# Rescheduling of the MLP stages and the PSUM ring in the pipelined DLRM tower: one table read moved, bank map changed, waits split

A Trainium2 kernel in raw Bass, reviewed for correctness before it was run.

## The reference

~~~python
import numpy as np
import jax
import jax.numpy as jnp
def _softmax(x, axis=-1):
    return jax.nn.softmax(x, axis=axis)
def _gelu(x):
    return jax.nn.gelu(x, approximate=True)
def _silu(x):
    return jax.nn.silu(x)
def _sigmoid(x):
    return jax.nn.sigmoid(x)
def _layernorm(x, axis=-1, eps=1e-05):
    m = jnp.mean(x, axis=axis, keepdims=True)
    v = jnp.var(x, axis=axis, keepdims=True)
    return (x - m) / jnp.sqrt(v + eps)
def _scatter_add(tgt, idx, src, axis=0):
    return tgt.at[idx].add(src)
def _segment_sum(src, seg, n):
    return jax.ops.segment_sum(src, seg, n)
kernel_name = 'mk_dlrm_tower_d1_rec_r8_1f0086'
def setup_inputs(seed: int=0):
    np.random.seed(seed)
    _w = jnp.asarray
    def _rec_inputs():
        import jax
        import jax.numpy as jnp
        _tk = jax.random.key(seed)
        ids = jnp.stack([jax.random.randint(jax.random.fold_in(_tk, 200 + f), (2048,), 0, v, jnp.int32) for f, v in enumerate([1000, 1250, 1250, 1250, 1250, 1250, 12500, 1250, 12500, 12500, 125000, 12500, 1250, 1250, 1250, 12500, 1250, 12500, 12500, 1250, 1000, 1000, 12500, 1250, 1250, 1000])], axis=1)
        tbl_0 = 0.05 * jax.random.normal(jax.random.fold_in(_tk, 500 + 0), (1000, 128), jnp.float32)
        tbl_1 = 0.05 * jax.random.normal(jax.random.fold_in(_tk, 500 + 1), (1250, 128), jnp.float32)
        tbl_2 = 0.05 * jax.random.normal(jax.random.fold_in(_tk, 500 + 2), (1250, 128), jnp.float32)
        tbl_3 = 0.05 * jax.random.normal(jax.random.fold_in(_tk, 500 + 3), (1250, 128), jnp.float32)
        tbl_4 = 0.05 * jax.random.normal(jax.random.fold_in(_tk, 500 + 4), (1250, 128), jnp.float32)
        tbl_5 = 0.05 * jax.random.normal(jax.random.fold_in(_tk, 500 + 5), (1250, 128), jnp.float32)
        tbl_6 = 0.05 * jax.random.normal(jax.random.fold_in(_tk, 500 + 6), (12500, 128), jnp.float32)
        tbl_7 = 0.05 * jax.random.normal(jax.random.fold_in(_tk, 500 + 7), (1250, 128), jnp.float32)
        tbl_8 = 0.05 * jax.random.normal(jax.random.fold_in(_tk, 500 + 8), (12500, 128), jnp.float32)
        tbl_9 = 0.05 * jax.random.normal(jax.random.fold_in(_tk, 500 + 9), (12500, 128), jnp.float32)
        tbl_10 = 0.05 * jax.random.normal(jax.random.fold_in(_tk, 500 + 10), (125000, 128), jnp.float32)
        tbl_11 = 0.05 * jax.random.normal(jax.random.fold_in(_tk, 500 + 11), (12500, 128), jnp.float32)
        tbl_12 = 0.05 * jax.random.normal(jax.random.fold_in(_tk, 500 + 12), (1250, 128), jnp.float32)
        tbl_13 = 0.05 * jax.random.normal(jax.random.fold_in(_tk, 500 + 13), (1250, 128), jnp.float32)
        tbl_14 = 0.05 * jax.random.normal(jax.random.fold_in(_tk, 500 + 14), (1250, 128), jnp.float32)
        tbl_15 = 0.05 * jax.random.normal(jax.random.fold_in(_tk, 500 + 15), (12500, 128), jnp.float32)
        tbl_16 = 0.05 * jax.random.normal(jax.random.fold_in(_tk, 500 + 16), (1250, 128), jnp.float32)
        tbl_17 = 0.05 * jax.random.normal(jax.random.fold_in(_tk, 500 + 17), (12500, 128), jnp.float32)
        tbl_18 = 0.05 * jax.random.normal(jax.random.fold_in(_tk, 500 + 18), (12500, 128), jnp.float32)
        tbl_19 = 0.05 * jax.random.normal(jax.random.fold_in(_tk, 500 + 19), (1250, 128), jnp.float32)
        tbl_20 = 0.05 * jax.random.normal(jax.random.fold_in(_tk, 500 + 20), (1000, 128), jnp.float32)
        tbl_21 = 0.05 * jax.random.normal(jax.random.fold_in(_tk, 500 + 21), (1000, 128), jnp.float32)
        tbl_22 = 0.05 * jax.random.normal(jax.random.fold_in(_tk, 500 + 22), (12500, 128), jnp.float32)
        tbl_23 = 0.05 * jax.random.normal(jax.random.fold_in(_tk, 500 + 23), (1250, 128), jnp.float32)
        tbl_24 = 0.05 * jax.random.normal(jax.random.fold_in(_tk, 500 + 24), (1250, 128), jnp.float32)
        tbl_25 = 0.05 * jax.random.normal(jax.random.fold_in(_tk, 500 + 25), (1000, 128), jnp.float32)
        _rk = jax.random.fold_in(_tk, 7)
        r_bottom_output = -0.000520686 + 1.00062 * jax.random.normal(jax.random.fold_in(_rk, 101), (2048, 128), jnp.float32)
        W_top1 = 0.0456912 * jax.random.normal(jax.random.fold_in(_tk, 801), (479, 512), jnp.float32)
        W_top2 = 0.0441942 * jax.random.normal(jax.random.fold_in(_tk, 802), (512, 256), jnp.float32)
        W_top3 = 0.0625 * jax.random.normal(jax.random.fold_in(_tk, 803), (256, 1), jnp.float32)
        b_top1 = jnp.zeros((512,), jnp.float32)
        b_top2 = jnp.zeros((256,), jnp.float32)
        return (r_bottom_output, ids, tbl_0, tbl_1, tbl_2, tbl_3, tbl_4, tbl_5, tbl_6, tbl_7, tbl_8, tbl_9, tbl_10, tbl_11, tbl_12, tbl_13, tbl_14, tbl_15, tbl_16, tbl_17, tbl_18, tbl_19, tbl_20, tbl_21, tbl_22, tbl_23, tbl_24, tbl_25, W_top1, b_top1, W_top2, b_top2, W_top3)
    r_bottom_output, ids, tbl_0, tbl_1, tbl_2, tbl_3, tbl_4, tbl_5, tbl_6, tbl_7, tbl_8, tbl_9, tbl_10, tbl_11, tbl_12, tbl_13, tbl_14, tbl_15, tbl_16, tbl_17, tbl_18, tbl_19, tbl_20, tbl_21, tbl_22, tbl_23, tbl_24, tbl_25, W_top1, b_top1, W_top2, b_top2, W_top3 = _rec_inputs()
    def _L0_rec_setup():
        import jax, jax.numpy as jnp
        import numpy as np
        NUM_FEATURES = 27
        _TRIU_I, _TRIU_J = np.triu_indices(NUM_FEATURES, k=1)
        key = jax.random.key(seed)
        k1, k2 = jax.random.split(key)
        bottom_output = jax.random.normal(k1, (2048, 128), dtype=jnp.float32)
        embeddings = jax.random.normal(k2, (2048, 26, 128), dtype=jnp.float32)
        return {'bottom_output': bottom_output, 'embeddings': embeddings}
    _L0_rec_all = _L0_rec_setup()
    _L0_rec_in = {k: v for k, v in _L0_rec_all.items() if k in ()}
    del _L0_rec_all
    return {'r_bottom_output': r_bottom_output, 'ids': ids, 'tbl_0': tbl_0, 'tbl_1': tbl_1, 'tbl_2': tbl_2, 'tbl_3': tbl_3, 'tbl_4': tbl_4, 'tbl_5': tbl_5, 'tbl_6': tbl_6, 'tbl_7': tbl_7, 'tbl_8': tbl_8, 'tbl_9': tbl_9, 'tbl_10': tbl_10, 'tbl_11': tbl_11, 'tbl_12': tbl_12, 'tbl_13': tbl_13, 'tbl_14': tbl_14, 'tbl_15': tbl_15, 'tbl_16': tbl_16, 'tbl_17': tbl_17, 'tbl_18': tbl_18, 'tbl_19': tbl_19, 'tbl_20': tbl_20, 'tbl_21': tbl_21, 'tbl_22': tbl_22, 'tbl_23': tbl_23, 'tbl_24': tbl_24, 'tbl_25': tbl_25, 'W_top1': W_top1, 'b_top1': b_top1, 'W_top2': W_top2, 'b_top2': b_top2, 'W_top3': W_top3}
def reference(r_bottom_output, ids, tbl_0, tbl_1, tbl_2, tbl_3, tbl_4, tbl_5, tbl_6, tbl_7, tbl_8, tbl_9, tbl_10, tbl_11, tbl_12, tbl_13, tbl_14, tbl_15, tbl_16, tbl_17, tbl_18, tbl_19, tbl_20, tbl_21, tbl_22, tbl_23, tbl_24, tbl_25, W_top1, b_top1, W_top2, b_top2, W_top3):
    import jax
    import jax.numpy as jnp
    def _L0_rec_ref(bottom_output, embeddings):
        import jax, jax.numpy as jnp
        import numpy as np
        NUM_FEATURES = 27
        _TRIU_I, _TRIU_J = np.triu_indices(NUM_FEATURES, k=1)
        all_emb = jnp.concatenate([bottom_output[:, None, :], embeddings], axis=1)
        gram = jnp.einsum('bfd,bgd->bfg', all_emb, all_emb)
        return gram[:, _TRIU_I, _TRIU_J]
    e = jnp.stack([tbl_0[ids[:, 0]], tbl_1[ids[:, 1]], tbl_2[ids[:, 2]], tbl_3[ids[:, 3]], tbl_4[ids[:, 4]], tbl_5[ids[:, 5]], tbl_6[ids[:, 6]], tbl_7[ids[:, 7]], tbl_8[ids[:, 8]], tbl_9[ids[:, 9]], tbl_10[ids[:, 10]], tbl_11[ids[:, 11]], tbl_12[ids[:, 12]], tbl_13[ids[:, 13]], tbl_14[ids[:, 14]], tbl_15[ids[:, 15]], tbl_16[ids[:, 16]], tbl_17[ids[:, 17]], tbl_18[ids[:, 18]], tbl_19[ids[:, 19]], tbl_20[ids[:, 20]], tbl_21[ids[:, 21]], tbl_22[ids[:, 22]], tbl_23[ids[:, 23]], tbl_24[ids[:, 24]], tbl_25[ids[:, 25]]], axis=1)
    z = _L0_rec_ref(r_bottom_output, e)
    z = z.reshape(z.shape[0], -1)
    h = jnp.concatenate([z, r_bottom_output], axis=1)
    h = jnp.maximum(h @ W_top1 + b_top1, 0.0)
    h = jnp.maximum(h @ W_top2 + b_top2, 0.0)
    y = h @ W_top3
    return y
_drawn_inputs = setup_inputs
def setup_inputs(seed=0):
    import zlib
    import numpy as np
    out = dict(_drawn_inputs(seed))
    spreads = {'b_top1': (0.0, 0.1), 'b_top2': (0.0, 0.1)}
    factors = {}
    for name, (base, spread) in spreads.items():
        noise = np.random.default_rng([zlib.crc32(name.encode()), seed]).standard_normal(out[name].shape)
        drawn = base * np.exp(spread * noise) if base else spread * noise
        out[name] = jnp.asarray(drawn.astype(out[name].dtype))
    for name, factor in factors.items():
        out[name] = (out[name] * factor).astype(out[name].dtype)
    return out
~~~

## The kernel before

This version passed the check below.

~~~python
import concourse.bass as bass
from concourse import mybir
from contextlib import ExitStack
BATCH = 2048
D = 128
N_TABLES = 26
N_FEAT = N_TABLES + 1
P = 128
TILES = BATCH // P
PAIR = 2
STEPS = TILES // PAIR
MB = PAIR * P
ROWS_PER_BLOCK = 125
ONE_HOT = {0: 1000, 20: 1000, 21: 1000, 25: 1000, 1: 1250, 2: 1250, 3: 1250}
OH = list(ONE_HOT)
OH_BLOCKS = [ONE_HOT[f] // ROWS_PER_BLOCK for f in OH]
MAX_BLOCKS = max(OH_BLOCKS)
OH_AT = [sum(OH_BLOCKS[:m]) for m in range(len(OH))]
BLOCK_KINDS = sorted(set(OH_BLOCKS))
GATHERED = [f for f in range(N_TABLES) if f not in ONE_HOT]
SLOTS = [-1] + GATHERED + OH
N_ROWS = 1 + len(GATHERED)
GROUP = 4
GROUPS = -(-N_ROWS // GROUP)
FPAD = 28
QUAD = 32
HALF = N_FEAT // 2
ROWS_PER_K = 9
KT = N_FEAT // ROWS_PER_K
KP = ROWS_PER_K * HALF
TROW = N_FEAT + HALF
H1, H2 = 512, 256
NT1, NT2 = H1 // P, H2 // P
AHEAD = [("A", m) for m in range(5)]
READ_AFTER = {1: [5], 3: [6]}
RING_T0 = [e for j in range(GROUPS) for e in [("T", 0, j)] + [("A", m) for m in READ_AFTER.get(j, [])]]
EARLY_T1 = GROUPS - 1
RING = (RING_T0 + [("T", 1, j) for j in range(EARLY_T1)] + [("P", 0)]
        + [("T", 1, j) for j in range(EARLY_T1, GROUPS)] + AHEAD[:1] + [("P", 1)] + AHEAD[1:])
ENTRIES = len(RING)
BANKS = 3
PASSES = STEPS + 1
assert ENTRIES == PAIR * GROUPS + PAIR + len(OH)
def group_features(j):
    return range(j * GROUP, min((j + 1) * GROUP, N_ROWS))
def group_gathers(j):
    return [f for f in group_features(j) if f > 0]
def bank_of(entry):
    return RING.index(entry) % BANKS
def filled(step, entry, last=False):
    if last and entry == ("P", 1):
        return filled(step, entry) - 1
    if isinstance(step, int) and step == 0 and entry in AHEAD:
        return AHEAD.index(entry) + 1
    body = step - 1 if entry in AHEAD else step
    return len(AHEAD) + ENTRIES * body + RING.index(entry) + 1
def freed(body, entry):
    i = RING.index(entry)
    before = i - BANKS
    if before < 0:
        if isinstance(body, int) and body == 0:
            return max([n + 1 for n, e in enumerate(AHEAD) if bank_of(e) == i], default=0)
        before = max(k for k in range(ENTRIES) if k % BANKS == i) - ENTRIES
    return len(AHEAD) + ENTRIES * body + before + 1
def dlrm_tower(nc, bottom, ids, oh_ids, tables, oh_tables, row_ids, w1_pairs, w1_bottom, b1, w2, b2, w3, y):
    fp32, fp32r = mybir.dt.float32, mybir.dt.float32r
    ACT = mybir.ActivationFunctionType
    ALU = mybir.AluOpType
    ctx = ExitStack()
    with ctx:
        def sb(name, shape, dt=fp32):
            return ctx.enter_context(nc.sbuf_tensor(name, shape, dt))
        def ps(name, shape):
            return ctx.enter_context(nc.psum_tensor(name, shape, fp32))
        def sem(name):
            return ctx.enter_context(nc.semaphore(name))
        NG = len(GATHERED)
        ids_sb = sb("ids_sb", [P, PAIR, NG], mybir.dt.uint32)
        emb = sb("emb", [P, PAIR, N_ROWS, D])
        embT = sb("embT", [D, PAIR, P, FPAD])
        gramT = sb("gramT", [P, PAIR, N_FEAT + 1, TROW])
        pairs = sb("pairs", [P, PAIR, KT * KP])
        pairsT = sb("pairsT", [KP, KT, PAIR, P])
        w1z_sb = sb("w1z_sb", [KP, KT, H1])
        w1b_sb = sb("w1b_sb", [D, H1])
        w2_sb = sb("w2_sb", [P, NT1, H2])
        w3_sb = sb("w3_sb", [P, NT2])
        b1_sb = sb("b1_sb", [P, NT1])
        b2_sb = sb("b2_sb", [P, NT2])
        h1_sb = sb("h1_sb", [P, NT1, MB])
        h2_sb = sb("h2_sb", [P, NT2, MB])
        y_sb = sb("y_sb", [1, STEPS, MB])
        ident = sb("ident", [P, P])
        oh_ids_sb = gramT[0:len(OH), :, :, :].rearrange("f s g c -> f (s g c)")[:, 0:BATCH].bitcast(mybir.dt.int32)
        oh_ids_f = sb("oh_ids_f", [len(OH), STEPS, MB], fp32r)
        pick = sb("pick", [len(OH), len(OH), ROWS_PER_BLOCK], fp32r)
        row_ids_sb = sb("row_ids_sb", [ROWS_PER_BLOCK, len(BLOCK_KINDS), MAX_BLOCKS])
        staged = [sb(f"staged{i}", [ROWS_PER_BLOCK, MAX_BLOCKS, D]) for i in range(2)]
        table_hi = sb("table_hi", [ROWS_PER_BLOCK, sum(OH_BLOCKS), D], fp32r)
        table_lo = sb("table_lo", [ROWS_PER_BLOCK, sum(OH_BLOCKS), D], fp32r)
        onehot = [sb(f"onehot{i}", [ROWS_PER_BLOCK, MAX_BLOCKS, MB], fp32r) for i in range(2)]
        ring = [ps(f"ring{i}", [P, GROUP, P]) for i in range(BANKS)]
        gram_ps = ps("gram_ps", [P, QUAD, QUAD])
        id_ps = ps("id_ps", [P, 512])
        mlp_ps = [ps(f"mlp_ps{i}", [P, 512]) for i in range(2)]
        s_ids = [sem(f"ids_loaded_{s}") for s in range(PAIR)]
        s_bot = [sem(f"bottom_loaded_{s}") for s in range(PAIR)]
        s_const = sem("row_ids_loaded")
        s_tab = [sem(f"table_staged_{i}") for i in range(2)]
        s_w = sem("weights_loaded")
        s_id0 = sem("ident_zeroed")
        s_ident = sem("ident_ready")
        s_gz = sem("gram_psum_zeroed")
        s_emb = [[sem(f"gathered_{s}_{j}") for j in range(GROUPS)] for s in range(PAIR)]
        s_pick = sem("pick_and_ids_ready")
        s_hi = sem("table_hi_ready")
        s_lo = sem("table_lo_ready")
        s_bc = sem("ids_broadcast")
        s_oh = sem("onehot_ready")
        s_fill = sem("ring_filled")
        s_free = sem("ring_copied_out")
        s_gram = sem("gram_done")
        s_gT = sem("gram_transposed")
        s_wrap = sem("gram_wrapped")
        s_pack = sem("pairs_packed")
        s_m1 = sem("h1_products")
        s_h1 = sem("h1_ready")
        s_m2 = sem("h2_products")
        s_h2 = sem("h2_ready")
        s_m3 = sem("y_product")
        s_y = sem("y_ready")
        s_out = sem("y_stored")
        def nth(step, m):
            return len(OH) * step + m + 1
        block = ctx.enter_context(nc.Block())
        @block.sync
        def _(sp):
            def load_tile(step, slot):
                t = step * PAIR + slot
                sp.dma_start(ids_sb[:, slot, :], ids[:, bass.ds(t, 1), :].rearrange("p t f -> p (t f)")).then_inc(s_ids[slot], 16)
                sp.dma_start(emb[:, slot, 0, :], bottom[bass.ds(t * P, P), :]).then_inc(s_bot[slot], 16)
            load_tile(0, 0)
            sp.dma_start(oh_ids_sb, oh_ids).then_inc(s_const, 16)
            sp.dma_start(row_ids_sb[:, :, :], row_ids).then_inc(s_const, 16)
            for m, n in enumerate(OH_BLOCKS):
                if m >= 2:
                    sp.wait_ge(s_hi, m - 1)
                    sp.wait_ge(s_lo, m - 1)
                sp.dma_start(staged[m % 2][:, 0:n, :], oh_tables[m].rearrange("(p n) d -> p n d", n=n)).then_inc(s_tab[m % 2], 16)
                if m == 0:
                    load_tile(0, 1)
            sp.dma_start(w1z_sb[:, :, :], w1_pairs.rearrange("(k p) n -> p k n", p=KP)).then_inc(s_w, 16)
            sp.dma_start(w1b_sb[:, :], w1_bottom).then_inc(s_w, 16)
            sp.dma_start(w2_sb[:, :, :], w2.rearrange("(k p) n -> p k n", p=P)).then_inc(s_w, 16)
            sp.dma_start(w3_sb[:, :], w3).then_inc(s_w, 16)
            sp.dma_start(b1_sb[:, :], b1).then_inc(s_w, 16)
            sp.dma_start(b2_sb[:, :], b2).then_inc(s_w, 16)
            with sp.Fori(1, STEPS) as step:
                for slot in range(PAIR):
                    sp.wait_ge(s_fill, filled(step - 1, ("T", slot, GROUPS - 1)))
                    load_tile(step, slot)
            sp.wait_ge(s_y, PASSES)
            sp.dma_start(y.rearrange("b o -> o b"), y_sb[:, :, :].rearrange("o s m -> o (s m)")).then_inc(s_out, 16)
            sp.wait_ge(s_out, 16)
        @block.gpsimd
        def _(pool):
            pool.memset(ident[:, :], 0.0).then_inc(s_id0, 1)
            pool.wait_ge(s_id0, 1)
            pool.affine_select(out=ident[:, :], in_=ident[:, :], compare_op=ALU.not_equal, fill=1.0,
                               base=0, pattern=[[-1, P]], channel_multiplier=1).then_inc(s_ident, 1)
            def gather(step, slot, wait):
                pool.wait_ge(s_ids[slot], 16 * (step + 1))
                for j in range(GROUPS):
                    if wait:
                        pool.wait_ge(s_fill, filled(step - 1, ("T", slot, j)))
                        pool.nop(nofuse=True)
                    for f in group_gathers(j):
                        pool.indirect_dma_start(
                            out=emb[:, slot, f, :], out_offset=None, in_=tables[f - 1],
                            in_offset=bass.IndirectOffsetOnAxis(ap=ids_sb[:, slot, f - 1:f], axis=0),
                        ).then_inc(s_emb[slot][j], 16)
            for slot in range(PAIR):
                gather(0, slot, False)
            with pool.Fori(1, STEPS) as step:
                for slot in range(PAIR):
                    gather(step, slot, True)
        @block.tensor
        def _(pe):
            def wait_bank(body, entry):
                n = freed(body, entry)
                if not (isinstance(n, int) and n == 0):
                    pe.wait_ge(s_free, n)
            def broadcast_ids(step, m):
                if not (isinstance(step, int) and nth(step, m) == 1):
                    pe.wait_ge(s_oh, nth(step, m) - 1)
                    pe.nop(nofuse=True)
                pe.matmul(id_ps[0:ROWS_PER_BLOCK, 0:MB], pick[:, m, :],
                          oh_ids_f[:, bass.ds(step, 1), :].rearrange("f s m -> f (s m)"),
                          start=True, stop=True).then_inc(s_bc, 1)
            def read_table(step, body, m, first=False):
                entry = ("A", m)
                pe.wait_ge(s_oh, nth(step, m))
                if first:
                    pe.wait_ge(s_lo, m + 1)
                    pe.wait_ge(s_hi, m + 1)
                if body is not None:
                    wait_bank(body, entry)
                out = ring[bank_of(entry)][:, 0:PAIR, :].rearrange("p s b -> p (s b)")
                n = OH_BLOCKS[m]
                for b in range(n):
                    for part in (table_hi, table_lo):
                        last = pe.matmul(out, part[:, OH_AT[m] + b, :], onehot[m % 2][:, b, :],
                                         start=(b == 0 and part is table_hi), stop=(b == n - 1 and part is table_lo))
                last.then_inc(s_fill, 1)
            def transpose_group(step, slot, j, first):
                entry = ("T", slot, j)
                if j == 0:
                    pe.wait_ge(s_bot[slot], 16 * (step + 1))
                pe.wait_ge(s_emb[slot][j], 16 * len(group_gathers(j)) * (step + 1))
                wait_bank(step, entry)
                for i, f in enumerate(group_features(j)):
                    last = pe.transpose(ring[bank_of(entry)][:, i, :], emb[:, slot, f, :], ident[:, :])
                last.then_inc(s_fill, 1)
            def gram(step, slot, first):
                pe.wait_ge(s_free, filled(step, RING_T0[-1] if slot == 0 else ("T", 1, GROUPS - 1)))
                if first and slot == 0:
                    pe.wait_ge(s_gz, 1)
                else:
                    pe.wait_ge(s_gT, step * PAIR + slot)
                for q in range(QUAD):
                    for s in range(P // QUAD):
                        e = embT[:, slot, s * QUAD + q, 0:N_FEAT]
                        last = pe.matmul(gram_ps[s * QUAD:s * QUAD + N_FEAT, q, 0:N_FEAT], e, e,
                                         start=True, stop=True)
                last.then_inc(s_gram, 1)
            def transpose_pairs(step, slot):
                entry = ("P", slot)
                pe.wait_ge(s_pack, step * PAIR + slot + 1)
                wait_bank(step, entry)
                for k in range(KT):
                    last = pe.transpose(ring[bank_of(entry)][0:KP, k, :], pairs[:, slot, k * KP:(k + 1) * KP], ident[:, :])
                last.then_inc(s_fill, 1)
            def h1_products(p, n, tiles):
                if n >= 2:
                    pe.wait_ge(s_h1, p * NT1 + n - 1)
                out = mlp_ps[n % 2][:, 0:P * len(tiles)]
                at = slice(tiles[0], tiles[-1] + 1)
                for k in range(KT):
                    pe.matmul(out, w1z_sb[:, k, n * P:(n + 1) * P],
                              pairsT[:, k, at, :].rearrange("p s b -> p (s b)"), start=(k == 0), stop=False)
                pe.matmul(out, w1b_sb[:, n * P:(n + 1) * P], embT[:, at, :, 0],
                          start=False, stop=True).then_inc(s_m1, 1)
            def h2_products(p, n, tiles):
                pe.wait_ge(s_h1, (p + 1) * NT1)
                for k in range(NT1):
                    last = pe.matmul(mlp_ps[n][:, 0:P * len(tiles)], w2_sb[:, k, n * P:(n + 1) * P],
                                     h1_sb[:, k, 0:P * len(tiles)], start=(k == 0), stop=(k == NT1 - 1))
                last.then_inc(s_m2, 1)
            def y_product(p, tiles):
                pe.wait_ge(s_h2, (p + 1) * NT2)
                for k in range(NT2):
                    last = pe.matmul(mlp_ps[0][0:1, 0:P * len(tiles)], w3_sb[:, k:k + 1],
                                     h2_sb[:, k, 0:P * len(tiles)], start=(k == 0), stop=(k == NT2 - 1))
                last.then_inc(s_m3, 1)
            def mlp(p, tile):
                pe.wait_ge(s_y, p)
                for n in range(NT1):
                    h1_products(p, n, [tile])
                for n in range(NT2):
                    h2_products(p, n, [tile])
                y_product(p, [tile])
            def read_ahead(step, m):
                broadcast_ids(step + 1, m + 1)
                read_table(step + 1, step, m)
            both = [0, 1]
            def first_tile(step, first, last):
                for entry in RING_T0:
                    if entry[0] == "T":
                        transpose_group(step, 0, entry[2], first)
                    else:
                        if entry[1] + 1 < len(OH):
                            broadcast_ids(step, entry[1] + 1)
                        read_table(step, step, entry[1], first)
                if not last:
                    broadcast_ids(step + 1, 0)
                if not first:
                    h2_products(step - 1, 1, both)
                gram(step, 0, first)
            def step_of(step, first):
                first_tile(step, first, False)
                for j in range(EARLY_T1):
                    transpose_group(step, 1, j, first)
                transpose_pairs(step, 0)
                for j in range(EARLY_T1, GROUPS):
                    transpose_group(step, 1, j, first)
                if not first:
                    y_product(step - 1, both)
                gram(step, 1, first)
                read_ahead(step, 0)
                transpose_pairs(step, 1)
                read_ahead(step, 1)
                pe.wait_ge(s_free, filled(step, ("P", 1)))
                if first:
                    pe.wait_ge(s_w, 16 * 6)
                else:
                    pe.wait_ge(s_y, step)
                h1_products(step, 0, both)
                h1_products(step, 1, both)
                read_ahead(step, 2)
                h1_products(step, 2, both)
                h1_products(step, 3, both)
                read_ahead(step, 3)
                h2_products(step, 0, both)
                read_ahead(step, 4)
            def last_step(step):
                first_tile(step, False, True)
                for j in range(EARLY_T1):
                    transpose_group(step, 1, j, False)
                transpose_pairs(step, 0)
                y_product(step - 1, both)
                pe.wait_ge(s_free, filled(step, ("P", 0)))
                mlp(step, 0)
                for j in range(EARLY_T1, GROUPS):
                    transpose_group(step, 1, j, False)
                gram(step, 1, False)
                transpose_pairs(step, 1)
                pe.wait_ge(s_free, filled(step, ("P", 1), True))
                mlp(step + 1, 1)
            pe.wait_ge(s_pick, 2)
            pe.wait_ge(s_ident, 1)
            broadcast_ids(0, 0)
            for m in range(len(AHEAD)):
                broadcast_ids(0, m + 1)
                read_table(0, None, m, True)
            step_of(0, True)
            with pe.Fori(1, STEPS - 1) as step:
                step_of(step, False)
            last_step(STEPS - 1)
        @block.scalar
        def _(act):
            def copy_out(step, entry, last=False):
                act.wait_ge(s_fill, filled(step, entry, last))
                bank = ring[bank_of(entry)]
                if entry[0] == "A":
                    out, src = embT[:, :, :, N_ROWS + entry[1]], bank[:, 0:PAIR, :]
                elif entry[0] == "T":
                    n = len(group_features(entry[2]))
                    at = entry[2] * GROUP
                    out, src = embT[:, entry[1], :, at:at + n], bank[:, 0:n, :].rearrange("p f b -> p b f")
                else:
                    out, src = pairsT[:, :, entry[1], :], bank[0:KP, 0:KT, :]
                nc.scalar.copy(out, src).then_inc(s_free, 1)
            def pack_pairs(step, slot):
                t = step * PAIR + slot
                act.wait_ge(s_gT, t + 1)
                nc.scalar.copy(gramT[:, slot, HALF + 1:N_FEAT, N_FEAT:TROW],
                               gramT[:, slot, HALF + 1:N_FEAT, 0:HALF]).then_inc(s_wrap, 1)
                act.wait_ge(s_wrap, t + 1)
                skew = gramT[:, slot, :, :].rearrange("p g f -> p (g f)")[:, 1:1 + N_FEAT * (TROW + 1)]
                nc.scalar.copy(pairs[:, slot, :].rearrange("p (g c) -> p g c", c=HALF),
                               skew.rearrange("p (g c) -> p g c", c=TROW + 1)[:, :, 0:HALF]).then_inc(s_pack, 1)
            def h1_relu(p, n, tiles):
                act.wait_ge(s_m1, p * NT1 + n + 1)
                nc.scalar.activation(h1_sb[:, n, 0:P * len(tiles)], mlp_ps[n % 2][:, 0:P * len(tiles)], ACT.Relu,
                                     bias=b1_sb[:, n:n + 1]).then_inc(s_h1, 1)
            def h2_relu(p, n, tiles):
                act.wait_ge(s_m2, p * NT2 + n + 1)
                nc.scalar.activation(h2_sb[:, n, 0:P * len(tiles)], mlp_ps[n][:, 0:P * len(tiles)], ACT.Relu,
                                     bias=b2_sb[:, n:n + 1]).then_inc(s_h2, 1)
            def y_out(p, out):
                act.wait_ge(s_m3, p + 1)
                nc.scalar.copy(out, mlp_ps[0][0:1, 0:out.shape[1]]).then_inc(s_y, 1)
            def mlp(p, step, tile):
                for n in range(NT1):
                    h1_relu(p, n, [tile])
                for n in range(NT2):
                    h2_relu(p, n, [tile])
                y_out(p, y_sb[:, step, tile * P:(tile + 1) * P])
            both = [0, 1]
            def y_out_step(step):
                y_out(step, y_sb[:, bass.ds(step, 1), :].rearrange("o s m -> o (s m)"))
            def first_tile(step, first):
                for entry in RING_T0:
                    copy_out(step, entry)
                if not first:
                    h2_relu(step - 1, 1, both)
                pack_pairs(step, 0)
                for j in range(EARLY_T1):
                    copy_out(step, ("T", 1, j))
                copy_out(step, ("P", 0))
            def step_of(step, first):
                first_tile(step, first)
                for j in range(EARLY_T1, GROUPS):
                    copy_out(step, ("T", 1, j))
                if not first:
                    y_out_step(step - 1)
                pack_pairs(step, 1)
                copy_out(step + 1, ("A", 0))
                copy_out(step, ("P", 1))
                copy_out(step + 1, ("A", 1))
                h1_relu(step, 0, both)
                h1_relu(step, 1, both)
                copy_out(step + 1, ("A", 2))
                h1_relu(step, 2, both)
                h1_relu(step, 3, both)
                copy_out(step + 1, ("A", 3))
                h2_relu(step, 0, both)
                copy_out(step + 1, ("A", 4))
            def last_step(step):
                first_tile(step, False)
                y_out_step(step - 1)
                mlp(step, step, 0)
                for j in range(EARLY_T1, GROUPS):
                    copy_out(step, ("T", 1, j))
                pack_pairs(step, 1)
                copy_out(step, ("P", 1), True)
                mlp(step + 1, step, 1)
            for m, n in enumerate(OH_BLOCKS):
                act.wait_ge(s_tab[m % 2], 16 * (m // 2 + 1))
                nc.scalar.copy(table_hi[:, OH_AT[m]:OH_AT[m] + n, :], staged[m % 2][:, 0:n, :]).then_inc(s_hi, 1)
                if 1 <= m <= len(AHEAD):
                    copy_out(0, ("A", m - 1))
            act.wait_ge(s_w, 16 * 6)
            step_of(0, True)
            with act.Fori(1, STEPS - 1) as step:
                step_of(step, False)
            last_step(STEPS - 1)
        @block.vector
        def _(dve):
            def make_onehot(step, m, first=False):
                n = OH_BLOCKS[m]
                dve.wait_ge(s_bc, nth(step, m))
                if not (first and m < 2):
                    before = (step, m - 2) if m >= 2 else (step - 1, max(k for k in range(len(OH)) if k % 2 == m % 2))
                    dve.wait_ge(s_fill, filled(before[0], ("A", before[1])))
                rows = row_ids_sb[:, BLOCK_KINDS.index(n), 0:n]
                nc.vector.tensor_tensor(
                    out=onehot[m % 2][:, 0:n, :],
                    in0=id_ps[0:ROWS_PER_BLOCK, 0:MB].unsqueeze(1).to_broadcast([ROWS_PER_BLOCK, n, MB]),
                    in1=rows.unsqueeze(2).to_broadcast([ROWS_PER_BLOCK, n, MB]),
                    op=ALU.is_equal).then_inc(s_oh, 1)
            def transpose_gram(step, slot):
                t = step * PAIR + slot
                dve.wait_ge(s_gram, t + 1)
                nc.vector.transpose(gramT[:, slot, 0:N_FEAT, 0:QUAD],
                                    gram_ps[:, :, 0:N_FEAT].rearrange("p q g -> p g q")).then_inc(s_gT, 1)
            def step_of(step, first):
                for m in range(len(AHEAD) + 1, len(OH)):
                    make_onehot(step, m, first)
                make_onehot(step + 1, 0)
                transpose_gram(step, 0)
                transpose_gram(step, 1)
                for m in range(1, len(AHEAD) + 1):
                    make_onehot(step + 1, m)
            def last_step(step):
                for m in range(len(AHEAD) + 1, len(OH)):
                    make_onehot(step, m)
                transpose_gram(step, 0)
                transpose_gram(step, 1)
            def split_lo(m):
                n = OH_BLOCKS[m]
                dve.wait_ge(s_tab[m % 2], 16 * (m // 2 + 1))
                dve.wait_ge(s_hi, m + 1)
                nc.vector.tensor_tensor(out=table_lo[:, OH_AT[m]:OH_AT[m] + n, :], in0=staged[m % 2][:, 0:n, :],
                                        in1=table_hi[:, OH_AT[m]:OH_AT[m] + n, :].bitcast(fp32), op=ALU.subtract).then_inc(s_lo, 1)
            nc.vector.memset(gram_ps[:, :, :], 0.0).then_inc(s_gz, 1)
            dve.wait_ge(s_ident, 1)
            nc.vector.tensor_copy(pick[:, :, :], ident[0:len(OH), 0:len(OH)].unsqueeze(2).to_broadcast(
                [len(OH), len(OH), ROWS_PER_BLOCK])).then_inc(s_pick, 1)
            dve.wait_ge(s_const, 32)
            nc.vector.tensor_copy(oh_ids_f[:, :, :].rearrange("f s m -> f (s m)"), oh_ids_sb).then_inc(s_pick, 1)
            for m in range(len(OH)):
                if m <= len(AHEAD):
                    make_onehot(0, m, True)
                split_lo(m)
            step_of(0, True)
            with dve.Fori(1, STEPS - 1) as step:
                step_of(step, False)
            last_step(STEPS - 1)
def kernel(**inputs):
    import numpy as np
    import concourse.bacc as bacc
    from concourse import mybir as mb
    from concourse.bass_utils import run_bass_kernel_spmd as run
    nc = bacc.Bacc("TRN2", target_bir_lowering=False, num_devices=1)
    arrays = {}
    def dram_in(name, a):
        a = np.ascontiguousarray(a)
        arrays[name] = a
        return nc.dram_tensor(name, a.shape, mb.dt.from_np(a.dtype), kind="ExternalInput").ap()
    n_pairs = N_FEAT * HALF
    pair_row = {pair: i for i, pair in enumerate(zip(*(v.tolist() for v in np.triu_indices(N_FEAT, k=1))))}
    feature = [f + 1 for f in SLOTS]
    order = np.array([pair_row[tuple(sorted((feature[g], feature[(g + 1 + c) % N_FEAT])))]
                      for g in range(N_FEAT) for c in range(HALF)])
    row_ids = np.zeros((ROWS_PER_BLOCK, len(BLOCK_KINDS), MAX_BLOCKS), np.float32)
    for i, n in enumerate(BLOCK_KINDS):
        row_ids[:, i, :n] = np.arange(ROWS_PER_BLOCK * n).reshape(ROWS_PER_BLOCK, n)
    w1 = np.asarray(inputs["W_top1"])
    ids = np.asarray(inputs["ids"])
    args = [
        dram_in("bottom", inputs["r_bottom_output"]),
        dram_in("ids", ids[:, GATHERED].view(np.uint32).reshape(TILES, P, len(GATHERED)).transpose(1, 0, 2)),
        dram_in("oh_ids", ids[:, OH].T),
        [dram_in(f"tbl_{f}", inputs[f"tbl_{f}"]) for f in GATHERED],
        [dram_in(f"tbl_{f}", inputs[f"tbl_{f}"]) for f in OH],
        dram_in("row_ids", row_ids),
        dram_in("w1_pairs", w1[order]),
        dram_in("w1_bottom", w1[n_pairs:]),
        dram_in("b1", np.asarray(inputs["b_top1"]).reshape(NT1, P).T),
        dram_in("w2", inputs["W_top2"]),
        dram_in("b2", np.asarray(inputs["b_top2"]).reshape(NT2, P).T),
        dram_in("w3", np.asarray(inputs["W_top3"]).reshape(NT2, P).T),
    ]
    y = nc.dram_tensor("y", (BATCH, 1), mb.dt.float32, kind="ExternalOutput").ap()
    dlrm_tower(nc, *args, y)
    r = run(nc, [arrays], core_ids=[0])
    return r.results[0]["y"]
~~~

## The change

The change shortens stalls on the tensor engine in the two-tile pipeline. One more one-hot table read moves from the read-ahead into the step's first tile. The ring's last entry gets bank 1, so that a body no longer ends and the next begins in one bank of the three. The two h2 halves and the y product of the previous step are spread over the next step, between transposes and Gram products. `h1_products` starts with the bottom-feature matmul, so only the later pair matmuls wait for the packed pairs; half 0 of the h2 chain waits for h1 slices 0-2 together and for slice 3 just before using it, and the y chain waits for each operand slice just before using it.

~~~diff
--- before.py
+++ after.py
@@ -30,24 +30,27 @@
 KP = ROWS_PER_K * HALF
 TROW = N_FEAT + HALF
 H1, H2 = 512, 256
 NT1, NT2 = H1 // P, H2 // P
-AHEAD = [("A", m) for m in range(5)]
-READ_AFTER = {1: [5], 3: [6]}
+AHEAD = [("A", m) for m in range(4)]
+READ_AFTER = {1: [4], 3: [5], 4: [6]}
 RING_T0 = [e for j in range(GROUPS) for e in [("T", 0, j)] + [("A", m) for m in READ_AFTER.get(j, [])]]
 EARLY_T1 = GROUPS - 1
 RING = (RING_T0 + [("T", 1, j) for j in range(EARLY_T1)] + [("P", 0)]
         + [("T", 1, j) for j in range(EARLY_T1, GROUPS)] + AHEAD[:1] + [("P", 1)] + AHEAD[1:])
 ENTRIES = len(RING)
 BANKS = 3
+BANK = [i % BANKS for i in range(ENTRIES)]
+if ENTRIES % BANKS == 1:
+    BANK[-1] = 1
 PASSES = STEPS + 1
 assert ENTRIES == PAIR * GROUPS + PAIR + len(OH)
 def group_features(j):
     return range(j * GROUP, min((j + 1) * GROUP, N_ROWS))
 def group_gathers(j):
     return [f for f in group_features(j) if f > 0]
 def bank_of(entry):
-    return RING.index(entry) % BANKS
+    return BANK[RING.index(entry)]
 def filled(step, entry, last=False):
     if last and entry == ("P", 1):
         return filled(step, entry) - 1
     if isinstance(step, int) and step == 0 and entry in AHEAD:
@@ -55,13 +58,15 @@
     body = step - 1 if entry in AHEAD else step
     return len(AHEAD) + ENTRIES * body + RING.index(entry) + 1
 def freed(body, entry):
     i = RING.index(entry)
-    before = i - BANKS
-    if before < 0:
-        if isinstance(body, int) and body == 0:
-            return max([n + 1 for n, e in enumerate(AHEAD) if bank_of(e) == i], default=0)
-        before = max(k for k in range(ENTRIES) if k % BANKS == i) - ENTRIES
+    same = [k for k in range(ENTRIES) if BANK[k] == BANK[i]]
+    if i > same[0]:
+        before = same[same.index(i) - 1]
+    elif isinstance(body, int) and body == 0:
+        return max([n + 1 for n, e in enumerate(AHEAD) if bank_of(e) == BANK[i]], default=0)
+    else:
+        before = same[-1] - ENTRIES
     return len(AHEAD) + ENTRIES * body + before + 1
 def dlrm_tower(nc, bottom, ids, oh_ids, tables, oh_tables, row_ids, w1_pairs, w1_bottom, b1, w2, b2, w3, y):
     fp32, fp32r = mybir.dt.float32, mybir.dt.float32r
     ACT = mybir.ActivationFunctionType
@@ -239,34 +244,39 @@
                 wait_bank(step, entry)
                 for k in range(KT):
                     last = pe.transpose(ring[bank_of(entry)][0:KP, k, :], pairs[:, slot, k * KP:(k + 1) * KP], ident[:, :])
                 last.then_inc(s_fill, 1)
-            def h1_products(p, n, tiles):
+            def h1_products(p, n, tiles, pairs_in=None):
                 if n >= 2:
                     pe.wait_ge(s_h1, p * NT1 + n - 1)
                 out = mlp_ps[n % 2][:, 0:P * len(tiles)]
                 at = slice(tiles[0], tiles[-1] + 1)
+                pe.matmul(out, w1b_sb[:, n * P:(n + 1) * P], embT[:, at, :, 0], start=True, stop=False)
+                if n == 0:
+                    pe.wait_ge(s_free, pairs_in)
                 for k in range(KT):
-                    pe.matmul(out, w1z_sb[:, k, n * P:(n + 1) * P],
-                              pairsT[:, k, at, :].rearrange("p s b -> p (s b)"), start=(k == 0), stop=False)
-                pe.matmul(out, w1b_sb[:, n * P:(n + 1) * P], embT[:, at, :, 0],
-                          start=False, stop=True).then_inc(s_m1, 1)
+                    last = pe.matmul(out, w1z_sb[:, k, n * P:(n + 1) * P],
+                                     pairsT[:, k, at, :].rearrange("p s b -> p (s b)"), start=False, stop=(k == KT - 1))
+                last.then_inc(s_m1, 1)
             def h2_products(p, n, tiles):
-                pe.wait_ge(s_h1, (p + 1) * NT1)
                 for k in range(NT1):
+                    if n == 0 and k == 0:
+                        pe.wait_ge(s_h1, (p + 1) * NT1 - 1)
+                    if n == 0 and k == NT1 - 1:
+                        pe.wait_ge(s_h1, (p + 1) * NT1)
                     last = pe.matmul(mlp_ps[n][:, 0:P * len(tiles)], w2_sb[:, k, n * P:(n + 1) * P],
                                      h1_sb[:, k, 0:P * len(tiles)], start=(k == 0), stop=(k == NT1 - 1))
                 last.then_inc(s_m2, 1)
             def y_product(p, tiles):
-                pe.wait_ge(s_h2, (p + 1) * NT2)
                 for k in range(NT2):
+                    pe.wait_ge(s_h2, p * NT2 + k + 1)
                     last = pe.matmul(mlp_ps[0][0:1, 0:P * len(tiles)], w3_sb[:, k:k + 1],
                                      h2_sb[:, k, 0:P * len(tiles)], start=(k == 0), stop=(k == NT2 - 1))
                 last.then_inc(s_m3, 1)
-            def mlp(p, tile):
+            def mlp(p, tile, pairs_in):
                 pe.wait_ge(s_y, p)
                 for n in range(NT1):
-                    h1_products(p, n, [tile])
+                    h1_products(p, n, [tile], pairs_in)
                 for n in range(NT2):
                     h2_products(p, n, [tile])
                 y_product(p, [tile])
             def read_ahead(step, m):
@@ -283,9 +293,9 @@
                         read_table(step, step, entry[1], first)
                 if not last:
                     broadcast_ids(step + 1, 0)
                 if not first:
-                    h2_products(step - 1, 1, both)
+                    h2_products(step - 1, 0, both)
                 gram(step, 0, first)
             def step_of(step, first):
                 first_tile(step, first, False)
                 for j in range(EARLY_T1):
@@ -293,40 +303,38 @@
                 transpose_pairs(step, 0)
                 for j in range(EARLY_T1, GROUPS):
                     transpose_group(step, 1, j, first)
                 if not first:
-                    y_product(step - 1, both)
+                    h2_products(step - 1, 1, both)
                 gram(step, 1, first)
                 read_ahead(step, 0)
                 transpose_pairs(step, 1)
+                if not first:
+                    y_product(step - 1, both)
                 read_ahead(step, 1)
-                pe.wait_ge(s_free, filled(step, ("P", 1)))
                 if first:
                     pe.wait_ge(s_w, 16 * 6)
                 else:
                     pe.wait_ge(s_y, step)
-                h1_products(step, 0, both)
+                h1_products(step, 0, both, filled(step, ("P", 1)))
                 h1_products(step, 1, both)
                 read_ahead(step, 2)
                 h1_products(step, 2, both)
                 h1_products(step, 3, both)
                 read_ahead(step, 3)
-                h2_products(step, 0, both)
-                read_ahead(step, 4)
             def last_step(step):
                 first_tile(step, False, True)
                 for j in range(EARLY_T1):
                     transpose_group(step, 1, j, False)
                 transpose_pairs(step, 0)
+                h2_products(step - 1, 1, both)
                 y_product(step - 1, both)
-                pe.wait_ge(s_free, filled(step, ("P", 0)))
-                mlp(step, 0)
+                mlp(step, 0, filled(step, ("P", 0)))
                 for j in range(EARLY_T1, GROUPS):
                     transpose_group(step, 1, j, False)
                 gram(step, 1, False)
                 transpose_pairs(step, 1)
-                pe.wait_ge(s_free, filled(step, ("P", 1), True))
-                mlp(step + 1, 1)
+                mlp(step + 1, 1, filled(step, ("P", 1), True))
             pe.wait_ge(s_pick, 2)
             pe.wait_ge(s_ident, 1)
             broadcast_ids(0, 0)
             for m in range(len(AHEAD)):
@@ -382,33 +390,35 @@
             def first_tile(step, first):
                 for entry in RING_T0:
                     copy_out(step, entry)
                 if not first:
-                    h2_relu(step - 1, 1, both)
-                pack_pairs(step, 0)
+                    h2_relu(step - 1, 0, both)
                 for j in range(EARLY_T1):
                     copy_out(step, ("T", 1, j))
+                    if j == 1:
+                        pack_pairs(step, 0)
                 copy_out(step, ("P", 0))
             def step_of(step, first):
                 first_tile(step, first)
                 for j in range(EARLY_T1, GROUPS):
                     copy_out(step, ("T", 1, j))
                 if not first:
-                    y_out_step(step - 1)
+                    h2_relu(step - 1, 1, both)
                 pack_pairs(step, 1)
                 copy_out(step + 1, ("A", 0))
                 copy_out(step, ("P", 1))
+                if not first:
+                    y_out_step(step - 1)
                 copy_out(step + 1, ("A", 1))
                 h1_relu(step, 0, both)
                 h1_relu(step, 1, both)
                 copy_out(step + 1, ("A", 2))
                 h1_relu(step, 2, both)
                 h1_relu(step, 3, both)
                 copy_out(step + 1, ("A", 3))
-                h2_relu(step, 0, both)
-                copy_out(step + 1, ("A", 4))
             def last_step(step):
                 first_tile(step, False)
+                h2_relu(step - 1, 1, both)
                 y_out_step(step - 1)
                 mlp(step, step, 0)
                 for j in range(EARLY_T1, GROUPS):
                     copy_out(step, ("T", 1, j))
~~~

## The check

The check is the build for the chip, then a run in the instruction-level simulator with its race detector on. The run must end, and the outputs must be finite and agree with the reference within bounds. The ways it can end:

A. it passes
B. a data race: two accesses to the same memory (SBUF, PSUM or DRAM) that nothing orders, a PSUM bank conflict among them
C. a semaphore race: a wait that different increments can meet, or an increment or clear that is not ordered with a wait and can change what the wait sees
D. deadlock or hang: instructions wait on each other for ever, whether the build finds the cycle, the simulator stops, or the run times out
E. NaN or inf turns up in an output or on the way
F. wrong values: finite, but they differ from the reference by more than the check allows
G. a read of memory that was never written or still holds another tile's data, or an access out of bounds
H. the build refuses the kernel: no space, an operand or instruction that the hardware rules do not allow, or a check of the builder such as low-precision accumulation
I. the chip stops the program with an error

## The review, before the run

**Ring order and counts.** `RING` is now T00 T01 A4 T02 T03 A5 T04 A6 (0-7), T10-T13 (8-11), P0 (12), T14 (13), A0 (14), P1 (15), A1 A2 A3 (16-18). That is 19 entries, as the assert demands. `step_of` on PE fills in this order and ACT copies in it, with `pack_pairs(step, 0)` between T11 and T12. The last step omits A0 before P1, so the fill is 4+133+15, which is what `filled(step, entry) - 1` gives.

**Banks.** Bank 0 holds 0,3,6,9,12,15. Bank 1 holds 1,4,7,10,13,16,18. Bank 2 holds 2,5,8,11,14,17. `freed` walks these lists.
- A3 (18) waits for A1 (16).
- The next T00 waits for P1 at 19b+1, T01 for A3 at 19b+4, and A4 for A2 at 19b+3. Each matches the previous body's count.
- In body 0, T00 needs no wait because the prologue never uses bank 0. T01 waits for 4 and A4 for 3.

**Prologue (least trusted).** `read_table(0, None, m, True)` has no bank wait, and A0..A3 use banks 2,1,2,1. A2 reuses A0's bank. It waits `s_hi` ≥ 3, and ACT issues that third table copy after `copy_out(0, ("A", 0))`. A3 waits `s_hi` ≥ 4, raised after the copy-out of A1. The old version relied on the same order for A0 and A2. DVE makes one-hots 0..4 and PE broadcasts 0..4, so the counts agree.

**One-hot buffers.** DVE makes (step,5), (step,6), (step+1,0), two Gram transposes, then (step+1,1..4), which is PE's broadcast order. (step,5) waits for A3, (step,6) for A4 at index 2, and (step+1,0) for A6 at index 7. Each of those reads precedes any PE instruction that depends on the result. No cycle.

**Gram inputs.** `RING_T0[-1]` is now A6. `gram(step, 0)` therefore waits for all eight copy-outs, A4-A6 included. A0 of the next step is filled after `gram(step, 1)`.

**mlp_ps[0].**
- h2 half 0 starts at `s_h1` ≥ 4p+3, after relu 2 has read the bank and h1 slices 0-2 are ready. Slice 3 waits for 4p+4.
- y starts at `s_h2` ≥ 2p+1, after relu 0 has read the bank.
- The next h1 waits `s_y` ≥ step.

**mlp_ps[1].** h2 half 1 follows the 4p+4 wait made in half 0. h1 n=1 follows the 2p+2 wait in `y_product`. The accumulation chains open with one `start=True`, and no other matmul enters their bank before `stop`.

**h1_sb and h2_sb reuse.** `h1_relu(step, 0)` comes after `h2_relu(step - 1, 1)`, whose `s_m2` wait covers all reads of h1_sb. `h2_relu(step - 1, 0)` comes after the earlier step's `y_out`, whose `s_m3` wait covers h2_sb.

**Early bottom matmul.** It reads `embT[:, at, :, 0]`. The Gram wait for T14 (or A6 for the last step's tile 0) already covers T00/T10. Concurrent A copies write columns 20 and up, disjoint elements; the old schedule allowed such overlap too. Pair matmuls wait on `pairs_in` at n=0. In the first step `s_w` ≥ 96 precedes `w1b_sb`.

**Deadlock.** ACT's h2_relu 0 follows the A6 copy and PE issues its product before T10. ACT packs slot 0 after T11, while PE can issue through T13 before P0 needs `s_pack`. h2 half 1 follows T14 on both engines, or P0 in the last step. y follows P1 on both in the loop. `s_y` reaches 7+2 = 9 = `PASSES`.

**Other reuse.** `pairs`, `pairsT` and `gramT` are rewritten only after ACT has waited on the consuming fill or `s_m1`, or after PE has waited on ACT's later copies. SP and Pool waits go through `filled` and follow the new indices.

**Build and numerics.** Shapes and PSUM use (8 banks) are unchanged. Only a few more loop-dependent waits appear. The fp32 summation order changes slightly.

Chances: A 92%, B 3%, C 1%, D 2%, E 0.3%, F 0.7%, G 0.3%, H 0.6%, I 0.1%.
Forecast: A.

## The result

The version passed the check.

## An earlier try

An earlier version of this change failed with a data race:

~~~text
PsumBankConflict: PSUM bank conflict (core 0): Activation READ(mlp_ps0) and the earlier PE WRITE(mlp_ps0) both use PSUM bank 6, partitions 0-31, and nothing orders them: the earlier instruction is PE instruction #3529 and engine Activation is only synchronized with PE instructions through #3523. Two engines may not access one 2048-byte PSUM bank within the same 32-partition quadrant at the same time, reads included and whether or not their bytes overlap (here partitions 0-127 on PE and 0-127 on Activation): the bank is one single-ported RAM per partition and the hardware does not arbitrate. On trn2 the NEFF runs to completion and NRT reports TRAINIUM_NC_ERROR_TYPE_PSUM_COLLISION (NRT_EXEC_COMPLETED_WITH_ERR, code 1004), a colliding read can return corrupted data and a colliding Activation or DVE write is mostly dropped; measured for every pairing of a PE write, an Activation read or write and a DVE read or write in one block, clean across quadrants and across banks. Order the two with a semaphore wait, or put them on different banks. (neuron-cc's scheduler fences such pairs, in a pass concourse does not run; Tile serializes the accesses to each PSUM bank.)
[cut]
~~~

From that version to this one:

~~~diff
--- before.py
+++ after.py
@@ -259,8 +259,10 @@
                 last.then_inc(s_m1, 1)
             def h2_products(p, n, tiles):
                 for k in range(NT1):
-                    if n == 0:
-                        pe.wait_ge(s_h1, p * NT1 + k + 1)
+                    if n == 0 and k == 0:
+                        pe.wait_ge(s_h1, (p + 1) * NT1 - 1)
+                    if n == 0 and k == NT1 - 1:
+                        pe.wait_ge(s_h1, (p + 1) * NT1)
                     last = pe.matmul(mlp_ps[n][:, 0:P * len(tiles)], w2_sb[:, k, n * P:(n + 1) * P],
                                      h1_sb[:, k, 0:P * len(tiles)], start=(k == 0), stop=(k == NT1 - 1))
                 last.then_inc(s_m2, 1)
~~~

## Why

**The h2 chain and `mlp_ps[0]`: this place decided it.** `h1_products` writes `mlp_ps[n % 2]`, so the relus for n=0 and n=2 both read `mlp_ps[0]`. `h2_products` for n=0 then overwrites that bank with `start=(k == 0)`. Its k=0 matmul therefore needs h1 slice 0 as data and relu 2 finished as bank reader.

The passing code waits for the later of the two, `pe.wait_ge(s_h1, (p + 1) * NT1 - 1)`, which is 4p+3. At k=3 it waits for 4p+4, which makes slice 3 ready. That second wait also frees `mlp_ps[1]` from relu 3, so half 1 needs no wait of its own.

The earlier try waited `p * NT1 + k + 1`, only 4p+1 at k=0. Every operand slice was covered and the bank was not. The report names those two engines on that bank: "Activation READ(mlp_ps0) and the earlier PE WRITE(mlp_ps0)". These waits are the only difference between the try and the version that passed.

By the code, the exposed place is `mlp` in the last step, where half 0 directly follows h1 slice 3. There the newest wait before it is 4p+2. In the loop, `wait_bank` for T01 already asks for the copy-out of A3, which ACT issues after relu 3. The report does not name the trip, so this placing is a reading of the code.

**The y chain.** It also waits slice by slice, with `pe.wait_ge(s_h2, p * NT2 + k + 1)`, and is safe. The k=0 operand comes from h2_relu 0, which is itself the last reader of `mlp_ps[0]`. Data and bank become ready together at 2p+1.

**The ring.** Entry 18 (A3) moves to bank 1, and `freed` now searches `same`, the entries with equal `BANK`. A3 waits for A1, and the next body's T01 waits for A3. Had `freed` kept `i - BANKS`, A3 would have waited for P1, which ACT copies before A1, so its bank wait would not have covered A1's copy-out. By the code the order would then have rested on the `s_h1` waits of h1_products n=2 and n=3, whose relus ACT issues after that copy (not run).

**The prologue.** `read_table(0, None, m, True)` has no bank wait, and the reads use banks 2, 1, 2, 1. A2 is held by `s_hi` ≥ 3 and A3 by `s_hi` ≥ 4. ACT raises those counts after the copy-outs of A0 and A1. Moving a copy-out one table later would have lost that order (not run).

**The early bottom matmul.** It reads `embT[:, at, :, 0]` before the wait on `pairs_in`. The preceding `gram` has already waited for the copy-outs that fill that column. The `s_y` wait, or in the first step the absence of any earlier use, clears `mlp_ps[0]`. The pair matmuls for n=1 to 3 follow n=0's wait in PE order.

**What the evidence leaves open.** No run isolates the ring, the moved table read or the early matmul. Their safety rests on the code and on the one pass. No time is shown, so whether stalls became shorter is not settled.

## On a chip

No run on a chip is shown. The pass shows that the simulator found the accesses ordered and the values within bounds; the gain in time and the chip's own fp32 rounding in the reordered h1 sums remain open, since nothing shown bears on them.

## The review in hindsight

The forecast of A was right. The deciding step was "h2 half 0 starts at `s_h1` ≥ 4p+3, after relu 2 has read the bank and h1 slices 0-2 are ready." It treats the wait as serving two purposes, bank and operand, and the earlier try failed by serving only the operand.

The review did not say that this wait has no slack: a count lower by one would already have let PE write under relu 2 in the tail. It put its least trust in the prologue, whose bank waits were missing in the version before too; there A2 already relied on the same order after A0, while A3 sharing A1's bank is new. The `mlp_ps[0]` wait deserved that place more, because it was new and a weaker form of it failed. The reading of the prologue through the order of `s_hi` and the copy-outs still stands.

## What to carry to other kernels

When one wait in front of an accumulation chain is split into a wait per operand slice, check the first matmul against the last reader of its output bank as well as against its operand. In a two-bank rotation the operand may be ready while a later stage still reads that bank; here slice 0 was ready at 4p+1 and the bank at 4p+3. The Trainium skill's PSUM page treats any two engines in one bank and quadrant at the same time as a collision, reads included, so the first write must be ordered after the bank's last reader.
